# A change to a kernel

A Trainium2 kernel in raw Bass. Each change is traced through the code before it is run; then its result is given, and at the end why.

## The inputs

The reference program's inputs, by name, type and shape:

~~~text
x: float32 [625, 256]
src: int32 [20000]
dst: int32 [20000]
L0_gnn_W_l: float32 [256, 256]
L0_gnn_W_r: float32 [256, 256]
L0_gnn_b_r: float32 [256]
L0_mix_Wqkv: float32 [768, 256]
L0_mix_bqkv: float32 [768]
L0_mix_Wproj: float32 [256, 256]
L0_mix_bproj: float32 [256]
L0_mix_temperature: float32 [1, 8, 1, 1]
L0_ffn_W1: float32 [256, 1024]
L0_ffn_b1: float32 [1024]
L0_ffn_Wg: float32 [1024, 8]
L0_ffn_bg: float32 [8]
L0_ffn_Wd: float32 [8, 1024, 256]
L0_ffn_bd: float32 [8, 256]
~~~

## The kernel

This version passes the check below. Parts that the changes do not touch are left out, as marked.

~~~python
from contextlib import ExitStack
import concourse.bass as bass
from concourse import mybir
F32 = mybir.dt.float32
F16 = mybir.dt.float16
BF16 = mybir.dt.bfloat16
I32 = mybir.dt.int32
U32 = mybir.dt.uint32
ALU = mybir.AluOpType
ACT = mybir.ActivationFunctionType
AX = mybir.AxisListType
P = 128
LN_EPS = 1e-5
NORM_EPS = 1e-12
def gps_layer(nc, x, src, dst, w_qkv, b_qkv, w_lr, b_r, w_proj, b_proj, temp,
              w1, b1, wg, bg, wd, bd, rows_sorted, out):
    N, C = x.shape
    TP = 125
    T = N // TP
    KC = C // P
    NCH = src.shape[1]
    GC = 10
    NG = NCH // GC
    OHW = TP * (T - 1) + P
    H = temp.shape[1]
    D = C // H
    HG = P // D
    SC2 = float(D) ** 0.5
    SC = SC2 ** 0.5
    HID = w1.shape[2]
    KH = HID // P
    E = bg.shape[1]
    HALF = [(0, (N + 1) // 2), ((N + 1) // 2, N)]
    HW = HALF[0][1]
    BANK = 512
    SPLIT = [(0, BANK), (BANK, N)]
    EB = 4
    assert (T + E - 1) % EB == 0 and EB <= T
    assert N == T * TP and NG * GC == NCH and NG % 2 == 0 and H == 2 * HG
    with ExitStack() as ctx:
        def sb(name, shape, dt=F32):
            return ctx.enter_context(nc.sbuf_tensor(name, shape, dt))
        def sem(name):
            return ctx.enter_context(nc.semaphore(name))
        ps = ctx.enter_context(nc.psum_tensor("ps", [P, 8, BANK], F32))
        psf = ps[:, :, :].rearrange("p b n -> p (b n)")
        x_sb = sb("x_sb", [TP, T, C])
# ... lines 48 to 61 left out
        WD = E * KH * C
        OH = 2 * 2 * GC * OHW // 2
        BIG = 2 * KH * N
        LATE = -(-(OH - BIG) // (KH * C))
# ... lines 66 to 73 left out
        ids_m1 = sb("ids_m1", [TP, OHW], F16)
        ones_c = sb("ones_c", [P, P])
        sc2_col = sb("sc2_col", [P, 1])
        zeros = sb("zeros", [TP, BANK], BF16)
# ... lines 78 to 82 left out
        half_src = sb("half_src", [TP, NCH])
        in_tile = sb("in_tile", [TP, T, NG])
        flag_f = sb("flag_f", [1, T, NG])
        flag_g = sb("flag_g", [1, NG])
        flag_w = sb("flag_w", [1, T, NG])
        flag_m = sb("flag_m", [1, NG])
        flags = sb("flags", [1, NG], I32)
        at_sb = sb("at_sb", [P, T * N])
        qk_sb = sb("qk_sb", [P, 2560])
# ... lines 92 to 99 left out
        RW = rows_sorted.shape[1]
# ... lines 101 to 104 left out
        node = row[:, :, 2 * C + E]
        bn = sb("bn", [TP, T, 6])
        mv = sb("mv", [TP, T, 2])
        rstd = sb("rstd", [TP, T])
        xn = x2n
        xnT = sb("xnT", [P, KC, N])
        xb = sb("xb", [TP, T, C])
# ... lines 112 to 117 left out
        MA = sb("MA", [P, 2, P])
        ks = sb("ks", [P, 2])
        vs = sb("vs", [P, 2])
        NGB = 4
# ... lines 122 to 126 left out
        PW = N + N % 2
# ... lines 128 to 131 left out
        A = at_sb[0:TP, :].rearrange("p (t n) -> p t n", t=T)
        AT = big[0:TP, 0:T * N].rearrange("p (s n) -> p s n", s=T)
# ... lines 134 to 148 left out
        STEPS = T + E - 1
# ... lines 150 to 157 left out
        in_e = sem("in_e")
        in_x = sem("in_x")
        in_wqkv = sem("in_wqkv")
        in_bqkv = sem("in_bqkv")
# ... lines 162 to 169 left out
        pool_chain = sem("pool_chain")
        dve_chain = sem("dve_chain")
        flag_rows = sem("flag_rows")
        flag_sum = sem("flag_sum")
        flags_ready = sem("flags_ready")
        oh_ready = sem("oh_ready")
# ... lines 176 to 198 left out
        oh_free = sem("oh_free")
        var_ready = sem("var_ready")
        std_ready = sem("std_ready")
        xn_ready = sem("xn_ready")
        xT_ps = sem("xT_ps")
        xT_ready = sem("xT_ready")
# ... lines 205 to 236 left out
        stair_ready = sem("stair_ready")
        hT_staged = sem("hT_staged")
        selT_ps = sem("selT_ps")
        selT_ready = sem("selT_ready")
        bd_ps = sem("bd_ps")
        acc_ready = sem("acc_ready")
        e_ps = sem("e_ps")
        out_sent = sem("out_sent")
        AW = TP + 1
        TW = (T - 1) * TP
        def a_last(t):
            return ps[:, 5 + t // 4, P * (t % 4):P * (t % 4) + AW]
        def count_parts():
            for t in range(T):
                yield A[:, t, 0:TW], ps[0:TP, t, 0:TW + 1]
            yield A[:, 0:4, TW:N], ps[0:TP, 5, :].rearrange("p (t n) -> p t n", n=P)[:, :, 0:AW]
            yield A[:, 4, TW:N], ps[0:TP, 6, 0:AW]
        def at_block(s, t):
            return ps[0:TP, s, TP * t:TP * (t + 1)] if t < 4 else ps[0:TP, 5 + s // 4, TP * (s % 4):TP * (s % 4 + 1)]
        def at_parts():
            for s in range(T):
                yield AT[:, s, 0:TW], ps[0:TP, s, 0:TW]
            yield AT[:, 0:4, TW:N], ps[0:TP, 5, 0:TW].rearrange("p (s n) -> p s n", n=TP)
            yield AT[:, 4, TW:N], ps[0:TP, 6, 0:TP]
        ACT_STEPS = (5, 6)
        def wide(b):
            return psf[:, BANK * b:BANK * b + T * P].rearrange("p (t n) -> p t n", n=P)[:, :, 0:TP]
        def wide_h(b):
            return ps[:, b, :].bitcast(F16)[:, 0:T * P].rearrange("p (t n) -> p t n", n=P)[:, :, 0:TP]
        def x2T_bank(t):
            return ps[:, 4 + t % 4, 0:KC * TP].rearrange("p (c n) -> p c n", c=KC)
        ST_BANKS = (6, 7, 4, 5)
        RP_BANKS = ((0, 7), (2, 1))
        def tiles(row):
            return row.rearrange("p (t n) -> p t n", n=TP)
        units = [(hg, hf, m, pr) for hg in range(2) for hf in range(2) for m in range(T) for pr in range(2)]
        SLOTS = 3
        block = ctx.enter_context(nc.Block())
        @block.sync
        def _(sp):
            sp.dma_start(src_i[:, :], src).then_inc(in_e, 16)
            sp.dma_start(dst_i[:, :], dst).then_inc(in_e, 16)
            sp.dma_start(wqkv_sb[:, :, :], w_qkv).then_inc(in_wqkv, 16)
            sp.dma_start(bqkv_sb[:, :], b_qkv.partition_broadcast(TP)).then_inc(in_bqkv, 16)
            sp.dma_start(wlr_sb[:, :, :], w_lr).then_inc(in_wlr, 16)
            sp.dma_start(br_sb[:, :], b_r.partition_broadcast(TP)).then_inc(in_bias, 16)
            sp.dma_start(bproj_sb[:, :], b_proj.partition_broadcast(TP)).then_inc(in_bias, 16)
            sp.dma_start(temp_sb[:, :], temp.partition_broadcast(TP)).then_inc(in_bias, 16)
            sp.dma_start(wproj_sb[:, :, :], w_proj).then_inc(in_wproj, 16)
            sp.dma_start(w1_sb[:, :, :], w1).then_inc(in_w1, 16)
            sp.dma_start(b1_sb[:, :], b1).then_inc(in_gate, 16)
            sp.wait_ge(wg_zero, 1)
            sp.dma_start(wg_sb[:, :, 0:E], wg).then_inc(in_gate, 16)
            sp.dma_start(bg_sb[:, :], bg.partition_broadcast(TP)).then_inc(in_gate, 16)
            sp.dma_start(bd_sb[:, :], bd).then_inc(in_bd, 16)
            for e in range(E):
                if e == E - LATE:
                    sp.wait_ge(A_done, 1)
                sp.dma_start(wd_sb[:, e, :, :], wd[:, e, :, :]).then_inc(in_wd, 16)
            sp.wait_ge(rows_sent, 16 * T)
            sp.dma_start(row[:, :, :], rows_sorted.rearrange("(t p) c -> p t c", p=TP)).then_inc(rows_back, 16)
        @block.gpsimd
        def _(pool):
            made = [0]
            def step(ins):
                made[0] += 1
                ins.then_inc(pool_chain, 1)
                pool.wait_ge(pool_chain, made[0])
            step(nc.gpsimd.iota(node_ids[:, :], pattern=[[1, OHW]], base=0, channel_multiplier=0,
                                allow_small_or_imprecise_dtypes=True))
            step(nc.gpsimd.iota(ids_m1[:, :], pattern=[[1, OHW]], base=-1, channel_multiplier=0,
                                allow_small_or_imprecise_dtypes=True))
            step(nc.gpsimd.iota(thr[:, :], pattern=[[TP, T + 1]], base=0, channel_multiplier=0,
                                allow_small_or_imprecise_dtypes=True))
            for t in range(T):
                step(nc.gpsimd.memset(bits[:, t:t + 1], float(8 * 2 ** t)))
            step(nc.gpsimd.memset(ones_c[:, :], 1.0))
            step(nc.gpsimd.memset(ident[:, :], 0.0))
            step(nc.gpsimd.affine_select(out=ident[:, :], in_=ident[:, :], compare_op=ALU.not_equal, fill=1.0,
                                         base=0, pattern=[[-1, P]], channel_multiplier=1))
            step(nc.gpsimd.tensor_copy(identh[:, :], ident[:, :]))
            nc.gpsimd.memset(zeros[:, :], 0.0).then_inc(pool_const, 1)
            step(nc.gpsimd.iota(erank[:, :], pattern=[[-1, E]], base=E, channel_multiplier=0,
                                allow_small_or_imprecise_dtypes=True))
            step(nc.gpsimd.iota(step_m[:, :], pattern=[[1, STEPS]], base=-E, channel_multiplier=0,
                                allow_small_or_imprecise_dtypes=True))
            b4 = blk[:, :].rearrange("p (j d) -> p j d", d=D)
            step(nc.gpsimd.memset(blk[:, :], 1.0))
# ... lines 325 to 331 left out
            nc.gpsimd.memset(z[:, :, C:C + 1], 1.0).then_inc(pool_const, 1)
            pool.wait_ge(in_x, 16)
            pool.wait_ge(in_bias, 48)
            step(nc.gpsimd.tensor_tensor(br_sb[:, :], br_sb[:, :], bproj_sb[:, :], ALU.add))
            for t in range(T):
                ins = nc.gpsimd.tensor_tensor(xb[:, t, :], x_sb[:, t, :], br_sb[:, :], ALU.add)
            ins.then_inc(xb_ready, 1)
            nc.gpsimd.iota(node, pattern=[[TP, T]], base=0, channel_multiplier=1,
                           allow_small_or_imprecise_dtypes=True).then_inc(pool_const, 1)
            step(nc.gpsimd.memset(kx[:, :, :, P:P + 1], 1.0))
            pool.wait_ge(scales_ready, 1)
            for t in range(T):
                q4 = qk[:, t, :].rearrange("p (w h d) -> p w h d", w=2, d=D)
                k4 = [kx[:, t, hg, 0:P].rearrange("p (h d) -> p h d", d=D) for hg in range(2)]
                scale = [nrm[:, w, t, :, None].broadcast_to([TP, H, D]) for w in range(2)]
                ins = nc.gpsimd.tensor_tensor(q4[:, 0], q4[:, 0], scale[0], ALU.mult)
                for hg in range(2):
                    own = slice(HG * hg, HG * (hg + 1))
                    ins = nc.gpsimd.tensor_tensor(k4[hg], q4[:, 1, own], scale[1][:, own], ALU.mult)
                step(ins)
                parts = [(hl[:, t, 0, :, :, :], q4[:, 0])]
                parts += [(hl[:, t, 1, HG * hg:HG * (hg + 1), :, :], k4[hg]) for hg in range(2)]
                for halves, whole in parts:
                    step(nc.gpsimd.tensor_copy(halves[:, :, 0, :], whole))
                    ins = nc.gpsimd.tensor_tensor(halves[:, :, 1, :], whole, halves[:, :, 0, :], ALU.subtract)
                ins.then_inc(hl_ready, 1)
            pool.wait_ge(pool_const, 3)
# ... lines 359 to 368 left out
        def _(act):
            act.dma_start(x_sb[:, :, :], x.rearrange("(t p) c -> p t c", p=TP)).then_inc(in_x, 16)
            act.wait_ge(var_ready, 1)
            nc.scalar.activation(rstd[:, :], rstd[:, :], ACT.Sqrt).then_inc(std_ready, 1)
            for c in range(KC):
                act.wait_ge(xT_ps, c + 1)
# ... lines 375 to 382 left out
            def steps(first, last):
                with act.Fori(first, last) as i:
                    for b in range(2):
                        act.wait_ge(oh_free, 2 * i + b + 1)
                        for j in range(ACT_STEPS[b]):
                            col = i * (2 * GC) + (b * GC + j)
                            ins = nc.scalar.activation(oh[:, b, 0, j, :], ids_m1[:, :], ACT.Sign,
                                                       bias=half_src[:, bass.ds(col, 1)])
                        ins.then_inc(steps_ready, 1)
# ... lines 392 to 394 left out
            nc.scalar.activation(nrm[:, 1, :, :], nrm[:, 1, :, :], ACT.Sqrt).then_inc(norm_sd, 1)
            steps(1, NG // 2)
            act.wait_ge(A_done, 1)
            for counts, sums in count_parts():
# ... lines 399 to 407 left out
                w = hi - lo
                act.wait_ge(s_ps, u + 1)
                if u >= NGB:
                    act.wait_ge(g_used, (u - NGB) // 2 + 1)
                b = 2 * (u % SLOTS)
                nc.scalar.activation(g[:, u % NGB, :, 0:w], ps[0:TP, b:b + 2, 0:w], ACT.Square,
                                     bias=sc2_col[0:TP, :]).then_inc(g_ready, 1)
            for t in range(T):
                act.wait_ge(var2_ready, t + 1)
                nc.scalar.activation(rstd[:, t:t + 1], rstd[:, t:t + 1], ACT.Sqrt).then_inc(std2_ready, 1)
            for t in range(T):
                act.wait_ge(x2T_ps, t + 1)
                nc.scalar.copy(x2nT[:, :, TP * t:TP * (t + 1)], x2T_bank(t)).then_inc(x2T_ready, 1)
            act.wait_ge(in_gate, 48)
            def hidden(again):
                for k in range(KH):
                    act.wait_ge(f_ps, again * KH + k + 1)
                    nc.scalar.activation(hT[:, k, :], psf[:, 1024 * (k % 2):1024 * (k % 2) + N], ACT.Gelu,
                                         bias=b1_sb[:, k:k + 1]).then_inc(h_ready, 1)
            hidden(0)
            act.wait_ge(ex_in, 1)
            nc.scalar.activation(ex[:, :, :], lg[:, :, :], ACT.Exp).then_inc(ex_ready, 1)
            for c in range(KC):
                act.wait_ge(xT_ps, KC + c + 1)
                nc.scalar.copy(x2nT[:, c, :], psf[:, 1024 * c:1024 * c + N]).then_inc(xT_ready, 1)
            hidden(1)
            act.wait_ge(stair_ready, 1)
            act.wait_ge(h_ready, 2 * KH)
            with act.Fori(0, STEPS // EB) as i:
                for b in range(EB):
                    first = act.value_load(stair[0:1, 1, bass.ds(i * EB + b, 1)], max_val=(T - 1) * TP)
                    act.wait_ge(e_ps, i * EB + (b + 1))
                    nc.scalar.copy(hT_step[:, b, :, :], hT[:, :, bass.ds(first, TP)]).then_inc(hT_staged, 1)
        @block.vector
        def _(dve):
            made = [0]
            def step(ins):
                made[0] += 1
                ins.then_inc(dve_chain, 1)
                dve.wait_ge(dve_chain, made[0])
            step(nc.vector.memset(sc2_col[:, :], SC2))
            nc.vector.memset(wg_sb[:, :, :], 0.0).then_inc(wg_zero, 1)
            dve.wait_ge(in_e, 32)
            nc.vector.tensor_copy(src_f[:, :], src_i[:, :])
            step(nc.vector.tensor_copy(dst_f[:, :], dst_i[:, :]))
            nc.vector.tensor_scalar(half_src[:, :], src_f[:, :], -1.0, 0.5, ALU.mult, ALU.add).then_inc(half_ready, 1)
            dve.wait_ge(pool_chain, 3)
            step(nc.vector.tensor_tensor(ge, dst_f[:, None, :].broadcast_to([TP, T + 1, NCH]),
                                         thr[:, :, None].broadcast_to([TP, T + 1, NCH]), ALU.is_ge))
            step(nc.vector.tensor_tensor(inr, ge[:, 0:T, :], ge[:, 1:T + 1, :], ALU.subtract))
            nc.vector.tensor_reduce(in_tile[:, :, :], inr.rearrange("p k (g j) -> p k g j", j=GC),
                                    AX.X, ALU.add).then_inc(flag_rows, 1)
            dve.wait_ge(in_x, 16)
            for t in range(T):
                step(nc.vector.bn_stats(bn[:, t, :], x_sb[:, t, :]))
                step(nc.vector.bn_aggr(mv[:, t, :], bn[:, t, :]))
            nc.vector.tensor_scalar(rstd[:, :], mv[:, :, 1], LN_EPS, None, ALU.add).then_inc(var_ready, 1)
            dve.wait_ge(flag_sum, 1)
            dve.wait_ge(pool_chain, 3 + T)
            step(nc.vector.tensor_scalar(flag_f[:, :, :], ps[0:1, 6, 0:T * NG].rearrange(
                "p (k g) -> p k g", k=T), 0.0, None, ALU.is_gt))
            dve.wait_ge(std_ready, 1)
            step(nc.vector.reciprocal(rstd[:, :], rstd[:, :]))
            for t in range(T):
                ins = nc.vector.tensor_scalar(xn[:, t, :], x_sb[:, t, :], mv[:, t, 0:1], rstd[:, t:t + 1],
                                              ALU.subtract, ALU.mult)
            ins.then_inc(xn_ready, 1)
            dve.wait_ge(pool_chain, 8 + T)
            step(nc.vector.tensor_tensor(flag_w[:, :, :], flag_f[:, :, :],
                                         erank[0:1, 0:T, None].broadcast_to([1, T, NG]), ALU.mult))
            step(nc.vector.tensor_reduce(flag_m[:, :], flag_w[:, :, :].rearrange("p k g -> p g k"),
                                         AX.X, ALU.max))
            step(nc.vector.tensor_tensor(flag_w[:, :, :], flag_w[:, :, :],
                                         flag_m[:, None, :].broadcast_to([1, T, NG]), ALU.not_equal))
            step(nc.vector.tensor_tensor(flag_f[:, :, :], flag_f[:, :, :],
                                         bits[:, :, None].broadcast_to([1, T, NG]), ALU.mult))
            step(nc.vector.tensor_tensor(flag_f[:, :, :], flag_f[:, :, :], flag_w[:, :, :], ALU.mult))
            step(nc.vector.tensor_reduce(flag_g[:, :], flag_f[:, :, :].rearrange("p k g -> p g k"),
                                         AX.X, ALU.add))
            step(nc.vector.tensor_tensor(flag_g[:, :], flag_g[:, :], flag_m[:, :], ALU.subtract))
            nc.vector.tensor_scalar(flags[:, :], flag_g[:, :], float(E), None, ALU.add).then_inc(flags_ready, 1)
            def fill_chunk(b, j, col):
                ins = nc.vector.tensor_scalar(oh[:, b, 1, j, :], node_ids[:, :], dst_f[:, bass.ds(col, 1)], None,
                                              ALU.is_equal)
                if j >= ACT_STEPS[b]:
                    ins = nc.vector.tensor_scalar(oh[:, b, 0, j, :], ids_m1[:, :], src_f[:, bass.ds(col, 1)], 2.0,
                                                  ALU.is_ge, ALU.mult)
                if j == GC - 1:
                    ins.then_inc(oh_ready, 1)
            def fill(first, last):
                with dve.Fori(first, last) as i:
                    for b in range(2):
                        dve.wait_ge(oh_free, 2 * i + b + 1)
                        for j in range(GC):
                            fill_chunk(b, j, i * (2 * GC) + (b * GC + j))
            dve.wait_ge(in_bqkv, 16)
            dve.wait_ge(oh_free, 2)
            for t in range(T):
                dve.wait_ge(qkv_ps, t + 1)
                nc.vector.tensor_tensor(qk[:, t, :], ps[0:TP, 6 + t % 2, :], bqkv_sb[:, 0:2 * C], ALU.add)
                dve.wait_ge(z_copied, t + 1)
                nc.vector.tensor_tensor(v[:, t, :], ps[0:TP, 4 + t % 2, 0:C], bqkv_sb[:, 2 * C:3 * C], ALU.add
                                        ).then_inc(qkv_copied, 1)
                for n in range(2 * GC * t // T, 2 * GC * (t + 1) // T):
                    fill_chunk(n // GC, n % GC, n)
            dve.wait_ge(sq_ready, T)
            for w in range(2):
                ins = nc.vector.tensor_reduce(
                    nrm[:, w, :, :], sq[:, :, w * C:(w + 1) * C].rearrange("p t (h d) -> p t h d", d=D),
                    AX.X, ALU.add)
            ins.then_inc(norm_sq, 1)
            dve.wait_ge(vs_ps, 1)
            step(nc.vector.tensor_scalar(vs[:, :], ps[:, 7, 0:2], SC2 * SC2, None, ALU.mult))
            fill(1, 2)
            dve.wait_ge(norm_sd, 1)
            step(nc.vector.tensor_scalar(nrm[:, :, :, :], nrm[:, :, :, :], NORM_EPS, None, ALU.max))
            step(nc.vector.reciprocal(nrm[:, :, :, :], nrm[:, :, :, :]))
            dve.wait_ge(in_bias, 48)
            nc.vector.scalar_tensor_tensor(nrm[:, 0, :, :], nrm[:, 0, :, :], SC2,
                                           temp_sb[:, None, :].broadcast_to([TP, T, H]), ALU.mult, ALU.mult)
            nc.vector.tensor_scalar(nrm[:, 1, :, :], nrm[:, 1, :, :], SC, None, ALU.mult).then_inc(scales_ready, 1)
            fill(2, NG // 2)
            for n, (counts, sums) in enumerate(count_parts()):
                dve.wait_ge(A_left, n + 1)
                nc.vector.tensor_tensor(counts, sums[..., 1:counts.shape[-1] + 1], counts, ALU.subtract).then_inc(A_copied, 1)
            dve.wait_ge(m_ps, 1)
            for hg in range(2):
                nc.vector.tensor_tensor(MA[:, hg, :], ps[:, 4 + hg, 0:P], blk[:, :], ALU.mult)
                ins = nc.vector.tensor_scalar(ks[:, hg:hg + 1], ps[:, 4 + hg, P:P + 1], 2 * SC2, None, ALU.mult)
            ins.then_inc(m_ready, 1)
            dve.wait_ge(m_ready, 1)
# ... lines 539 to 541 left out
            for hg in range(2):
                dve.wait_ge(u_ps, hg + 1)
                nc.vector.scalar_tensor_tensor(uq[:, hg, :], psf[:, 1024 * hg:1024 * hg + N],
                                               ks[:, hg:hg + 1], qT[:, hg, :], ALU.add, ALU.mult
                                               ).then_inc(u_ready, 1)
            for hg in range(2):
                dve.wait_ge(n_ps, hg + 1)
                nc.vector.tensor_scalar(rn[:, hg, :], psf[:, 1024 * hg:1024 * hg + N],
                                        2.0 * N * SC2 * SC2, None, ALU.add).then_inc(n_ready, 1)
            dve.wait_ge(n_ready, 2)
            for hg in range(2):
                step(nc.vector.reciprocal(rn[:, hg, :], rn[:, hg, :]))
            for k in range(4):
                hg, (lo, hi) = k // 2, HALF[k % 2]
                dve.wait_ge(g_used, T * (k + 1))
                nc.vector.scalar_tensor_tensor(yT[:, hg, lo:hi], ps[:, 6 + k % 2, 0:hi - lo], vs[:, hg:hg + 1],
                                               rn[:, hg, lo:hi], ALU.add, ALU.mult).then_inc(y_ready, 1)
            for n, (counts, blocks) in enumerate(at_parts()):
                dve.wait_ge(AT_ps, min(n + 1, T))
                nc.vector.tensor_copy(counts, blocks).then_inc(AT_copied, 1)
            dve.wait_ge(xb_ready, 1)
            for t in range(T + 1):
                if t < T:
                    dve.wait_ge(rp_ps, t + 1)
                    a, rest = (ps[0:TP, b, :] for b in RP_BANKS[t % 2])
                    step(nc.vector.tensor_scalar(cnt[:, t:t + 1], a[:, C:C + 1], 2.0, None, ALU.max))
                    step(nc.vector.reciprocal(cnt[:, t:t + 1], cnt[:, t:t + 1]))
                    step(nc.vector.scalar_tensor_tensor(x2[:, t, :], a[:, 0:C], cnt[:, t:t + 1], xb[:, t, :],
                                                        ALU.mult, ALU.add))
                    nc.vector.tensor_tensor(x2[:, t, :], x2[:, t, :], rest[:, 0:C], ALU.add).then_inc(x2_ready, 1)
                    dve.wait_ge(x2_ready, t + 1)
                    step(nc.vector.bn_stats(bn[:, t, :], x2[:, t, :]))
                    step(nc.vector.bn_aggr(mv[:, t, :], bn[:, t, :]))
                    nc.vector.tensor_scalar(rstd[:, t:t + 1], mv[:, t, 1:2], LN_EPS, None, ALU.add
                                            ).then_inc(var2_ready, 1)
                if t >= 1:
                    dve.wait_ge(std2_ready, t)
                    step(nc.vector.reciprocal(rstd[:, t - 1:t], rstd[:, t - 1:t]))
                    nc.vector.tensor_scalar(x2n[:, t - 1, :], x2[:, t - 1, :], mv[:, t - 1, 0:1], rstd[:, t - 1:t],
                                            ALU.subtract, ALU.mult).then_inc(xn2_ready, 1)
            dve.wait_ge(xn2_ready, T)
            step(nc.vector.tensor_copy(xs[:, 0], x2n))
            step(nc.vector.tensor_tensor(v[:, :, :], x2n, xs[:, 0], ALU.subtract))
            step(nc.vector.tensor_copy(xs[:, 1], v[:, :, :]))
            step(nc.vector.tensor_tensor(v[:, :, :], v[:, :, :], xs[:, 1], ALU.subtract))
            nc.vector.tensor_copy(xs[:, 2], v[:, :, :]).then_inc(xs_ready, 1)
            step(nc.vector.tensor_reduce(part_sum[:, :], ident[:, :].rearrange("p (j d) -> p d j", d=D)[:, 0:E, :],
                                         AX.X, ALU.add))
            dve.wait_ge(lgT_ps, 1)
            nc.vector.tensor_copy(lgT, psf[:, 4 * BANK:4 * BANK + N]).then_inc(lgT_copied, 1)
            dve.wait_ge(lg_ps, 1)
            dve.wait_ge(in_gate, 48)
            step(nc.vector.tensor_tensor(lg[:, :, :], ps[0:TP, 4, 0:T * E].rearrange("p (t e) -> p t e", e=E),
                                         bg_sb[:, None, :].broadcast_to([TP, T, E]), ALU.add))
            step(nc.vector.tensor_reduce(mx[:, :], lg[:, :, :], AX.X, ALU.max))
            mxb = mx[:, :, None].broadcast_to([TP, T, E])
            nc.vector.tensor_tensor(lg[:, :, :], lg[:, :, :], mxb, ALU.subtract).then_inc(ex_in, 1)
            dve.wait_ge(ex_in, 1)
            step(nc.vector.scalar_tensor_tensor(eq[:, :, :], lg[:, :, :], 0.0,
                                                erank[:, None, :].broadcast_to([TP, T, E]),
                                                ALU.is_equal, ALU.mult))
            step(nc.vector.tensor_reduce(rk[:, :], eq[:, :, :], AX.X, ALU.max))
            nc.vector.tensor_tensor(eq[:, :, :], eq[:, :, :], rk[:, :, None].broadcast_to([TP, T, E]),
                                    ALU.is_equal).then_inc(rank_in, 1)
            dve.wait_ge(rank_in, 1)
            dve.wait_ge(ex_ready, 1)
            step(nc.vector.tensor_reduce(se[:, :], ex[:, :, :], AX.X, ALU.add))
            step(nc.vector.reciprocal(se[:, :], se[:, :]))
            nc.vector.tensor_tensor(selp, eq[:, :, :], se[:, :, None].broadcast_to([TP, T, E]), ALU.mult)
            dve.wait_ge(rank_ps, 1)
            pre = ps[0:TP, 5, 0:T * E].rearrange("p (t e) -> p e t", e=E)
            step(nc.vector.tensor_copy(tot[:, :, :], ps[0:TP, 6, 0:T * E].rearrange("p (t e) -> p e t", e=E)))
            flat = [a[:, :, :].rearrange("p e t -> p (e t)") for a in (tot, inc)]
            step(nc.vector.tensor_tensor_scan(flat[1], ones_c[0:TP, 0:T * E], flat[0], 0.0, ALU.mult, ALU.add))
            step(nc.vector.tensor_tensor(at_e[:, :, :], inc[:, :, :], tot[:, :, :], ALU.subtract))
            step(nc.vector.tensor_tensor(at_e[:, :, :], at_e[:, :, :], pre, ALU.add))
            step(nc.vector.tensor_tensor(at_e[:, :, :], at_e[:, :, :], eq[:, :, :].rearrange("p t e -> p e t"),
                                         ALU.mult))
            step(nc.vector.tensor_reduce(pos_f[:, :], at_e[:, :, :].rearrange("p e t -> p t e"), AX.X, ALU.add))
            nc.vector.tensor_copy(pos[:, :], pos_f[:, :]).then_inc(pos_ready, 1)
            for t in range(T):
                nc.vector.tensor_scalar(perm[:, t, :], node_ids[:, 0:PW], pos_f[:, t:t + 1], None, ALU.is_equal
                                        ).then_inc(perm_ready, 1)
            step(nc.vector.tensor_tensor(past[:, :, :], inc[0:1, 0:E - 1, T - 1:T].broadcast_to([1, E - 1, T - 1]),
                                         thr[0:1, None, 1:T].broadcast_to([1, E - 1, T - 1]), ALU.is_gt))
            step(nc.vector.tensor_reduce(end_at[:, :], past[:, :, :], AX.X, ALU.add))
            step(nc.vector.tensor_tensor(end_at[:, :], end_at[:, :], erank[0:1, 0:E - 1], ALU.subtract))
            step(nc.vector.tensor_tensor(ended[:, :, :], step_m[:, :, None].broadcast_to([1, STEPS, E - 1]),
                                         end_at[:, None, :].broadcast_to([1, STEPS, E - 1]), ALU.is_gt))
            step(nc.vector.tensor_reduce(stair_e[:, :], ended[:, :, :], AX.X, ALU.add))
            step(nc.vector.scalar_tensor_tensor(stair_t[:, :], step_m[:, :], float(E), stair_e[:, :],
                                                ALU.add, ALU.subtract))
            nc.vector.tensor_copy(stair_f[:, 0, :], stair_e[:, :])
            nc.vector.tensor_scalar(stair_f[:, 1, :], stair_t[:, :], float(TP), None, ALU.mult)
            step(nc.vector.tensor_scalar(stair_f[:, 2, :], stair_t[:, :], float(RW), None, ALU.mult))
            step(nc.vector.scalar_tensor_tensor(stair_f[:, 3, :], stair_f[:, 2, :], 2.0 * C, stair_e[:, :],
                                                ALU.add, ALU.add))
            nc.vector.tensor_copy(stair[:, :, :], stair_f[:, :, :]).then_inc(stair_ready, 1)
            dve.wait_ge(rows_back, 16)
            nc.vector.tensor_copy(node_u[:, :], node)
            dve.wait_ge(selT_ps, 1)
            nc.vector.tensor_copy(tiles(selT), wide(5)[0:E]).then_inc(selT_ready, 1)
            for t in range(T):
                dve.wait_ge(bd_ps, t + 1)
                nc.vector.tensor_tensor(x2[:, t, :], x2[:, t, :], ps[0:TP, t, 0:C], ALU.add
                                        ).then_inc(acc_ready, 1)
            rows_flat = row[:, :, :].rearrange("p t c -> p (t c)")
            dve.wait_ge(stair_ready, 1)
            with dve.Fori(0, STEPS // EB) as i:
                for b in range(EB):
                    at_row = dve.value_load(stair[0:1, 2, bass.ds(i * EB + b, 1)], max_val=(T - 1) * RW)
                    at_prob = dve.value_load(stair[0:1, 3, bass.ds(i * EB + b, 1)], max_val=T * RW - 1)
                    tile_x2 = rows_flat[:, bass.ds(at_row, C)]
                    dve.wait_ge(e_ps, i * EB + (EB + b + 1))
                    dve.wait_ge(acc_ready, i * EB + (T + b))
                    nc.vector.scalar_tensor_tensor(tile_x2, ps[0:TP, b, 0:C], rows_flat[:, bass.ds(at_prob, 1)],
                                                   tile_x2, ALU.mult, ALU.add).then_inc(acc_ready, 1)
        @block.tensor
        def _(pe):
            mm = nc.tensor.matmul
            pe.sem_inc(oh_free, 2)
            pe.wait_ge(pool_const, 1)
            pe.wait_ge(flag_rows, 1)
            mm(ps[0:1, 6, 0:T * NG], ones_c[0:TP, 0:1], in_tile[:, :, :].rearrange("p k g -> p (k g)"),
               start=True, stop=True).then_inc(flag_sum, 1)
            pe.wait_ge(xn_ready, 1)
            for c in range(KC):
                for t in range(T):
                    ins = nc.tensor.transpose(wide(2 * c)[:, t, :], xn[:, t, P * c:P * (c + 1)], ident[0:TP, 0:TP])
                ins.then_inc(xT_ps, 1)
            pe.wait_ge(in_wqkv, 16)
            pe.wait_ge(in_wlr, 16)
            pe.wait_ge(xT_ready, KC)
            for t in range(T):
                if t >= 2:
                    pe.wait_ge(qkv_copied, t - 1)
                    pe.wait_ge(z_copied, t - 1)
                own = slice(TP * t, TP * (t + 1))
                for lo, hi, b, w in ((0, 2 * C, 6 + t % 2, wqkv_sb[:, :, 0:2 * C]),
                                     (0, C, 4 + t % 2, wqkv_sb[:, :, 2 * C:3 * C]),
                                     (C, 2 * C, 4 + t % 2, wlr_sb[:, :, 0:C])):
                    for c in range(KC):
                        ins = mm(ps[0:TP, b, lo:hi], xnT[:, c, own], w[:, c, :], start=(c == 0), stop=(c == KC - 1))
                ins.then_inc(qkv_ps, 1)
            pe.wait_ge(qkv_copied, T)
            pe.wait_ge(z_copied, T)
            for hg in range(2):
                for t in range(T):
                    ins = mm(ps[:, 7, hg:hg + 1], v[:, t, P * hg:P * (hg + 1)], ones_c[0:TP, 0:1],
                             start=(t == 0), stop=(t == T - 1))
            ins.then_inc(vs_ps, 1)
            pe.wait_ge(flags_ready, 1)
            for b in range(7):
                mm(ps[:, b, :], zeros[:, 0:P], zeros[:, :], start=True, stop=False, skip_group_check=True)
            with pe.Fori(0, NG // 2) as i:
                for b in range(2):
                    code = pe.value_load(flags[0:1, bass.ds(i * 2 + b, 1)], min_val=0, max_val=8 * 2 ** T - 1)
                    first = nc.s_assert_within(code & 7, min_val=0, max_val=T - 1,
                                               skip_runtime_bounds_check_because="each group has edges, each of a tile")
                    pe.wait_ge(oh_ready, 2 * i + b + 1)
                    pe.wait_ge(steps_ready, 2 * i + b + 1)
                    for j in range(GC):
                        node_of = oh[:, b, 1, j, bass.ds(first * TP, P)]
                        mm(psf[:, bass.ds(first * BANK, TW + 1)], node_of, oh[:, b, 0, j, 0:TW + 1],
                           start=False, stop=False, skip_group_check=True)
                        mm(psf[:, bass.ds(first * P + 5 * BANK, AW)], node_of, oh[:, b, 0, j, TW:N + 1],
                           start=False, stop=False, skip_group_check=True)
                    with pe.If(code > 7):
                        for t in range(1, T):
                            with pe.If((code & (8 << t)) != 0):
                                for j in range(GC):
                                    node_of = oh[:, b, 1, j, TP * t:TP * t + P]
                                    mm(ps[:, t, 0:TW + 1], node_of, oh[:, b, 0, j, 0:TW + 1],
                                       start=False, stop=False, skip_group_check=True)
                                    mm(a_last(t), node_of, oh[:, b, 0, j, TW:N + 1],
                                       start=False, stop=False, skip_group_check=True)
                    mm(ps[:, 6, 256:384], zeros[:, 0:P], zeros[:, 0:P], start=False, stop=False,
                       skip_group_check=True).then_inc(oh_free, 1)
            for b in range(7):
                ins = mm(ps[:, b, 0:2], zeros[:, 0:P], zeros[:, 0:2], start=False, stop=True, skip_group_check=True)
            ins.then_inc(A_done, 1)
            pe.wait_ge(hl_ready, T)
# ... lines 724 to 730 left out
            for hg in range(2):
                for t in range(T):
                    ins = mm(ps[:, 4 + hg, 0:P + 1], kx[:, t, hg, 0:P], kx[:, t, hg, :], start=(t == 0),
                             stop=(t == T - 1))
            ins.then_inc(m_ps, 1)
# ... lines 736 to 749 left out
            for hg in range(2):
                for lo, hi in SPLIT:
                    ins = mm(psf[:, 1024 * hg + lo:1024 * hg + hi], MA[:, hg, :], qT[:, hg, lo:hi],
                             start=True, stop=True)
                ins.then_inc(u_ps, 1)
            for hg in range(2):
                pe.wait_ge(u_ready, hg + 1)
                for lo, hi in SPLIT:
                    ins = mm(psf[:, 1024 * hg + lo:1024 * hg + hi], blk[:, :], uq[:, hg, lo:hi],
                             start=True, stop=True)
                ins.then_inc(n_ps, 1)
            pe.wait_ge(n_ready, 2)
            pe.wait_ge(st_copied_a, H)
            pe.wait_ge(st_copied_v, H)
            def scores(u):
                hg, hf, m, pr = units[u]
                lo, hi = HALF[hf]
                if u >= SLOTS:
                    pe.wait_ge(g_ready, u - SLOTS + 1)
                for i in range(2):
                    h = HG * hg + 2 * pr + i
                    ins = mm(ps[0:TP, 2 * (u % SLOTS) + i, 0:hi - lo], st[:, 1, h, TP * m:TP * (m + 1)],
                             st[:, 0, h, lo:hi], start=True, stop=True)
                ins.then_inc(s_ps, 1)
            def values(u2):
# ... lines 775 to 780 left out
                for pr in range(2):
                    for i in range(2):
                        h = 2 * pr + i
                        ins = mm(ps[D * h:D * (h + 1), 6 + k % 2, 0:hi - lo],
                                 v[:, m, P * hg + D * h:P * hg + D * (h + 1)],
                                 g[:, (2 * u2 + pr) % NGB, i, 0:hi - lo], start=(m == 0), stop=(m == T - 1),
                                 tile_position=(0, D * h), skip_group_check=True)
                ins.then_inc(g_used, 1)
            U2 = len(units) // 2
# ... lines 790 to 803 left out
            for t in range(T):
# ... lines 805 to 808 left out
                for c in range(KC):
                    mm(ps[0:TP, b2, 0:C], xnT[:, c, own], wlr_sb[:, c, C:2 * C], start=(c == 0), stop=False)
                for c in range(KC):
                    mm(ps[0:TP, b2, 0:C], yT[:, c, own], wproj_sb[:, c, :], start=False, stop=(c == KC - 1))
                if t == 0:
                    pe.wait_ge(AT_copied, 7)
                for s in range(T):
                    ins = mm(ps[0:TP, b, 0:C + 1], AT[:, s, own], z[:, s, :], start=(s == 0), stop=(s == T - 1))
                ins.then_inc(rp_ps, 1)
            for t in range(T):
# ... lines 819 to 824 left out
            def hidden(again):
                for k in range(KH):
# ... lines 827 to 835 left out
                    for lo, hi in SPLIT:
                        for c in range(KC):
                            ins = mm(psf[:, 1024 * (k % 2) + lo:1024 * (k % 2) + hi],
                                     w1_sb[:, c, P * k:P * (k + 1)], x2nT[:, c, lo:hi],
                                     start=(c == 0), stop=(c == KC - 1))
                    ins.then_inc(f_ps, 1)
            def gate(half):
                pe.wait_ge(h_ready, 4 * (half + 1))
                for lo, hi in SPLIT:
                    for i in range(4):
                        k = 4 * half + i
                        ins = mm(psf[D * i:D * (i + 1), 4 * BANK + lo:4 * BANK + hi], wg_sb[:, k, :], hT[:, k, lo:hi],
                                 start=(half == 0), stop=(half == 1), tile_position=(0, D * i),
                                 skip_group_check=True)
                if half:
                    ins.then_inc(lgT_ps, 1)
# ... lines 852 to 857 left out
            for t in range(T):
                ins = mm(ps[0:TP, 4, E * t:E * (t + 1)], lgT[:, TP * t:TP * (t + 1)], part_sum[:, :],
                         start=True, stop=True)
            ins.then_inc(lg_ps, 1)
            pe.wait_ge(rank_in, 1)
            sel = eq[:, :, :].rearrange("p t e -> p (t e)")
            mm(ps[0:TP, 5, 0:T * E], tri[:, :], sel, start=True, stop=True)
            mm(ps[0:TP, 6, 0:T * E], ones_c[0:TP, 0:TP], sel, start=True, stop=True).then_inc(rank_ps, 1)
            pe.wait_ge(xs_ready, 1)
            pe.wait_ge(perm_ready, T)
            for c in range(KC):
                for lo, hi in SPLIT:
                    for n in range(3 * T):
                        ins = mm(psf[:, 1024 * c + lo:1024 * c + hi], xs[:, n // T, n % T, P * c:P * (c + 1)],
                                 perm[:, n % T, lo:hi], start=(n == 0), stop=(n == 3 * T - 1))
                ins.then_inc(xT_ps, 1)
# ... lines 874 to 878 left out
            for t in range(T):
                mm(ps[0:TP, t, 0:C], selT[:, TP * t:TP * (t + 1)], bd_sb[:, :],
                   start=True, stop=True).then_inc(bd_ps, 1)
            pe.wait_ge(in_wd, 16 * E)
            pe.wait_ge(stair_ready, 1)
# ... lines 884 to 893 left out
_OUT = (625, 256)
def kernel(**inputs):
# ... lines 896 to 899 left out
    def rows(w, k):
        return np.ascontiguousarray(w.reshape(k, 128, -1).transpose(1, 0, 2))
# ... lines 902 to 921 left out
    args = [nc.dram_tensor(f"in_{n}", v.shape, mybir.dt.from_np(v.dtype), kind="ExternalInput").ap()
            for n, v in arrays.items()]
    out = nc.dram_tensor("out_0", _OUT, F32, kind="ExternalOutput").ap()
    rows_sorted = nc.dram_tensor("rows_sorted", (625, 521), F32, kind="Internal").ap()
# ... lines 926 to 929 left out
~~~

## The check

Each version is built for the chip and then run in the instruction-level simulator with its race detector on. The run must end, and the outputs must be finite and agree with the reference within bounds. A version can fail by a data race, a semaphore race, a deadlock, NaN or inf, wrong values, a read of memory that it has not written, or a refusal by the build. The simulator fills memory that was never written with NaN and refuses most reads of bytes that still belong to an earlier tile.

## Change 1, to the kernel above

~~~diff
--- before.py
+++ after.py
@@ -276,6 +276,7 @@
         def _(sp):
             sp.dma_start(src_i[:, :], src).then_inc(in_e, 16)
             sp.dma_start(dst_i[:, :], dst).then_inc(in_e, 16)
+            sp.wait_ge(in_x, 16)
             sp.dma_start(wqkv_sb[:, :, :], w_qkv).then_inc(in_wqkv, 16)
             sp.dma_start(bqkv_sb[:, :], b_qkv.partition_broadcast(TP)).then_inc(in_bqkv, 16)
             sp.dma_start(wlr_sb[:, :, :], w_lr).then_inc(in_wlr, 16)
@@ -447,6 +448,17 @@
                 dve.wait_ge(dve_chain, made[0])
             step(nc.vector.memset(sc2_col[:, :], SC2))
             nc.vector.memset(wg_sb[:, :, :], 0.0).then_inc(wg_zero, 1)
+            dve.wait_ge(in_x, 16)
+            for t in range(T):
+                step(nc.vector.bn_stats(bn[:, t, :], x_sb[:, t, :]))
+                step(nc.vector.bn_aggr(mv[:, t, :], bn[:, t, :]))
+            nc.vector.tensor_scalar(rstd[:, :], mv[:, :, 1], LN_EPS, None, ALU.add).then_inc(var_ready, 1)
+            dve.wait_ge(std_ready, 1)
+            step(nc.vector.reciprocal(rstd[:, :], rstd[:, :]))
+            for t in range(T):
+                ins = nc.vector.tensor_scalar(xn[:, t, :], x_sb[:, t, :], mv[:, t, 0:1], rstd[:, t:t + 1],
+                                              ALU.subtract, ALU.mult)
+            ins.then_inc(xn_ready, 1)
             dve.wait_ge(in_e, 32)
             nc.vector.tensor_copy(src_f[:, :], src_i[:, :])
             step(nc.vector.tensor_copy(dst_f[:, :], dst_i[:, :]))
@@ -457,21 +469,10 @@
             step(nc.vector.tensor_tensor(inr, ge[:, 0:T, :], ge[:, 1:T + 1, :], ALU.subtract))
             nc.vector.tensor_reduce(in_tile[:, :, :], inr.rearrange("p k (g j) -> p k g j", j=GC),
                                     AX.X, ALU.add).then_inc(flag_rows, 1)
-            dve.wait_ge(in_x, 16)
-            for t in range(T):
-                step(nc.vector.bn_stats(bn[:, t, :], x_sb[:, t, :]))
-                step(nc.vector.bn_aggr(mv[:, t, :], bn[:, t, :]))
-            nc.vector.tensor_scalar(rstd[:, :], mv[:, :, 1], LN_EPS, None, ALU.add).then_inc(var_ready, 1)
             dve.wait_ge(flag_sum, 1)
             dve.wait_ge(pool_chain, 3 + T)
             step(nc.vector.tensor_scalar(flag_f[:, :, :], ps[0:1, 6, 0:T * NG].rearrange(
                 "p (k g) -> p k g", k=T), 0.0, None, ALU.is_gt))
-            dve.wait_ge(std_ready, 1)
-            step(nc.vector.reciprocal(rstd[:, :], rstd[:, :]))
-            for t in range(T):
-                ins = nc.vector.tensor_scalar(xn[:, t, :], x_sb[:, t, :], mv[:, t, 0:1], rstd[:, t:t + 1],
-                                              ALU.subtract, ALU.mult)
-            ins.then_inc(xn_ready, 1)
             dve.wait_ge(pool_chain, 8 + T)
             step(nc.vector.tensor_tensor(flag_w[:, :, :], flag_f[:, :, :],
                                          erank[0:1, 0:T, None].broadcast_to([1, T, NG]), ALU.mult))
@@ -661,14 +662,14 @@
             mm = nc.tensor.matmul
             pe.sem_inc(oh_free, 2)
             pe.wait_ge(pool_const, 1)
-            pe.wait_ge(flag_rows, 1)
-            mm(ps[0:1, 6, 0:T * NG], ones_c[0:TP, 0:1], in_tile[:, :, :].rearrange("p k g -> p (k g)"),
-               start=True, stop=True).then_inc(flag_sum, 1)
             pe.wait_ge(xn_ready, 1)
             for c in range(KC):
                 for t in range(T):
                     ins = nc.tensor.transpose(wide(2 * c)[:, t, :], xn[:, t, P * c:P * (c + 1)], ident[0:TP, 0:TP])
                 ins.then_inc(xT_ps, 1)
+            pe.wait_ge(flag_rows, 1)
+            mm(ps[0:1, 6, 0:T * NG], ones_c[0:TP, 0:1], in_tile[:, :, :].rearrange("p k g -> p (k g)"),
+               start=True, stop=True).then_inc(flag_sum, 1)
             pe.wait_ge(in_wqkv, 16)
             pe.wait_ge(in_wlr, 16)
             pe.wait_ge(xT_ready, KC)
~~~

### Trace

1. Hunks in order.
- SP gains `sp.wait_ge(in_x, 16)` after the two `in_e` loads.
- DVE gains, before `dve.wait_ge(in_e, 32)`, the LayerNorm block: `bn`, `mv`, `rstd`, `xn`; it waits on `in_x` and `std_ready` and increments `var_ready` and `xn_ready`.
- DVE loses the same block from two places: statistics after `flag_rows`, and reciprocal plus `xn` after the `flag_f` read.
- PE moves the flag matmul (bank 6, waits `flag_rows`, increments `flag_sum`) from before the transposes to after them.

2. Sizes: `_OUT = (625, 256)` gives N=625, C=256, TP=125, T=5, KC=2.

3. Can the SP wait hang? `in_x` rises by 16 from `act.dma_start(x_sb...)`, the first ACT instruction, which waits on nothing. It is the only printed increment of `in_x`, so 16 means that x has landed. The later SP loads feed waits only; none of them is needed for `in_x`. No cycle.

4. Moved statistics: `bn_stats` reads `x_sb` after `in_x` 16. Each `bn_stats` and `bn_aggr` is followed by a `dve_chain` wait, so `mv` is complete before `rstd`. ACT waits `var_ready` 1, takes the square root and increments `std_ready`; DVE waits for that before the stepped reciprocal. `made` is a running count at build time, so moving steps renumbers them consistently. The values are unchanged.

5. Does `xn` share bytes with `ge` or `inr`, which DVE now writes while PE may be transposing `xn`? `xn = x2n`, and the definitions of `x2n`, `ge` and `inr` are in omitted lines. This cannot be decided from the print and is left aside.

6. Can PE and DVE block each other? DVE reaches `xn_ready` needing only `in_x` and ACT. PE passes `pool_const` 1, `xn_ready` 1, does the transposes, then waits `flag_rows`. DVE gets there through `in_e` 32 and `pool_chain` 3, neither of which needs PE. PE then issues the flag matmul, and DVE's `flag_sum` wait opens. No cycle here.

7. Transpose operands: `ident` is stepped on Pool before `zeros` increments `pool_const`, so the identity is ready. Transposes write `wide(0)` and `wide(2)`: 5*128=640 columns each, hence banks 0-1 and 2-3. The flag matmul writes bank 6 only, so these outputs do not meet. `in_tile` is covered by `flag_rows`, and `ones_c` by the same Pool chain.

8. Who reads bank 6, and who writes it next? The reader is DVE: `flag_f` from `ps[0:1, 6, 0:T * NG]`, after `flag_sum` and `pool_chain` 3+T=8. The next writer is PE's QKV loop at t=0: `(0, 2 * C, 6 + t % 2, ...)`, that is `ps[0:TP, 6, 0:512]`, start at c=0. It covers partition 0 and all 512 columns, so it includes the flag counts.

9. What ordered these before? PE ran flag matmul, then `pe.wait_ge(xn_ready, 1)`. DVE incremented `xn_ready` after the stepped `flag_f` read, so that wait carried the bank-6 read to PE. Every later QKV write was behind it.

10. What orders them now? `xn_ready` is incremented before DVE even waits `in_e`, so it says nothing of the read. After the flag matmul, PE waits:
- `in_wqkv` 16 and `in_wlr` 16: SP loads, which depend on `in_x` only.
- `xT_ready` 2: its wait on `xT_ps` appears in the ACT loop over c; the copy lines are partly left out, but it follows transposes that PE issued before the flag matmul. No printed line ties it to `flag_f`.
- At t=0 and t=1 the loop skips the `qkv_copied` and `z_copied` waits.
`flags_ready`, which does follow the read, is awaited only after the whole QKV section.

11. Is the overlap real in time? By the time DVE reaches `flag_rows`, it has done two large compares over T+1 and T rows of NCH, so the transposes and ACT copies are likely finished, and the weights may be loaded. PE may then issue the QKV matmul directly behind the flag matmul, while DVE is starting its read of bank 6. The Trainium skill's PSUM page says that a TensorE write and a VectorE read of one bank and quadrant at once collide, and asks for a semaphore guard by bank. Here none exists; partition 0 is in the first quadrant of both accesses.

12. Remaining place: t=2 writes bank 6 again after `qkv_copied` 1, which DVE gives after `flag_f`; only t=0 is exposed. Bank 7 at t=1 holds no flag data. `flag_w` and the `erank` wait (`pool_chain` 13) keep their order.

13. Weighing: no hang is visible. The first fault is PE's t=0 write to bank 6 against DVE's unordered read of the flag counts. Corrupted flags could follow, but the race detector should meet the unordered pair first. The forecast is a data race, a PSUM bank conflict.

Verdict before the run: it fails with a data race (chance of passing: 6 in 100).

### Result

The version failed with a data race.

~~~text
PsumBankConflict: PSUM bank conflict (core 0): DVE READ(ps) and the earlier PE WRITE(ps) both use PSUM bank 6, partitions 0-31, and nothing orders them: the earlier instruction is PE instruction #13 and engine DVE is only synchronized with PE instructions through #11.
Prior Instruction I-1493 :  PE Matmult out=[dt.float32@ps_set+3072:[[4096, 125], [1, 512]]] in=[dt.float32@wqkv_sb_set+768:[[1536, 128], [1, 512]], dt.float32@xnT_set+625:[[1250, 128], [1, 125]]] start_tensor_calc=False stop_tensor_calc=True tile_size=(128, 128) tile_position=(0, 0) 
Current Instruction I-743 : DVE TensorScalarPtr wait:S[pool_chain]>=8 out=[dt.float32@flag_f_set:[[80, 1], [1, 80]]] in=[dt.float32@ps_set+3072:[[4096, 1], [1, 80]], 0] op0=AluOpType.is_gt reverse0=False op1=AluOpType.bypass reverse1=False apply_transpose=False is_tensor_scalar_addr=False is_scalar_tensor_tensor=False is_tensor_tensor_scan=False negate_second_output=False  update:S[dve_chain]++1
~~~

## Trying a fix

Steps 8 to 10 found this: PE #13 is the t=0, c=1 QKV matmul into bank 6, and DVE's `flag_f` read is ordered only through PE #11. PE must wait for that read; `flags_ready` follows it and needs no QKV result.

~~~diff
--- before.py
+++ after.py
@@ -671,4 +671,5 @@
             mm(ps[0:1, 6, 0:T * NG], ones_c[0:TP, 0:1], in_tile[:, :, :].rearrange("p k g -> p (k g)"),
                start=True, stop=True).then_inc(flag_sum, 1)
+            pe.wait_ge(flags_ready, 1)
             pe.wait_ge(in_wqkv, 16)
             pe.wait_ge(in_wlr, 16)
~~~

The new wait puts every QKV write behind the stepped `flag_f` read, and also behind the reads of `ge` and `inr`. It cannot close a cycle: DVE reaches `flags_ready` from `flag_sum`, already issued, and `pool_chain` 13, the `erank` step, before it waits on `qkv_ps`. The later wait on the same count stays harmless. A sharing of bytes in left-out lines is the remaining risk, and a small one, since the moved blocks ran before the reported conflict. Chance of passing: 93 in 100.

The patched version passed the check.

The run confirms that the pair is ordered and that no fault behind it shows; the patched version was not run on a chip. The patch cures the fault but orders more than needed: the QKV matmuls at t=0 and t=1 now wait for the whole flag computation, as the later ones already did through `qkv_copied`, so the overlap of those two tiles with the steps after `flag_f` is given up. A narrower place is a PE wait for that read alone, for instance `dve_chain` at 16 (not run).

## Why change 1 failed

The rule is that two engines' accesses to one PSUM bank and quadrant need an order between them, from the Trainium skill's PSUM page. Before the change `pe.wait_ge(xn_ready, 1)` gave it, because DVE raised `xn_ready` after the stepped `flag_f` read. The same page says that such a collision raises an error and mostly corrupts the read, so on a chip the flag counts could come out wrong (not run).

The trace in hindsight. The forecast was right. Steps 8 to 10 decided it. Step 11 is false in "two large compares over T+1 and T rows": the first is `ALU.is_ge` over T+1 rows, the second is `ALU.subtract` giving T rows. Nothing rests on it. Step 5, on whether `xn` shares bytes with `ge` or `inr`, rested on left-out lines; the patched version keeps those writes unordered against the transposes and passes, which settles it for the simulator. Step 10 rested partly on the left-out ACT copy lines, and the message confirms that they do not order the pair.

To carry over. When a block that raises a semaphore is moved ahead of other accesses on its engine, list which PSUM accesses that semaphore also ordered for the waiting engine, and check that something still orders each of them against that engine's next access to the same bank and quadrant.
